# A change to a kernel

A Trainium2 kernel in raw Bass. Each change is traced through the code before it is run; then its result is given, and at the end why.

## The inputs

From the reference program:

~~~python
kernel_name = 'mk_metaformer_d2_conv_nchw1024_r4_d5f992'
~~~

The reference program's inputs, by name, type and shape:

~~~text
x: float32 [4, 256, 24, 24]
L0_conv_global_token: float32 [1, 1, 64]
L0_conv_in_proj_w: float32 [256, 64]
L0_conv_conv_w: float32 [128, 4]
L0_conv_conv_b: float32 [128]
L0_conv_x_proj_w: float32 [36, 128]
L0_conv_dt_proj_w: float32 [128, 4]
L0_conv_dt_proj_b: float32 [128]
L0_conv_A_log: float32 [128, 16]
L0_conv_D: float32 [128]
L0_conv_out_proj_w: float32 [64, 128]
L0_ffn_gate_w: float32 [8, 256]
L0_ffn_w1: float32 [8, 1024, 256]
L0_ffn_w2: float32 [8, 256, 1024]
L1_conv_global_token: float32 [1, 1, 64]
L1_conv_in_proj_w: float32 [256, 64]
L1_conv_conv_w: float32 [128, 4]
L1_conv_conv_b: float32 [128]
L1_conv_x_proj_w: float32 [36, 128]
L1_conv_dt_proj_w: float32 [128, 4]
L1_conv_dt_proj_b: float32 [128]
L1_conv_A_log: float32 [128, 16]
L1_conv_D: float32 [128]
L1_conv_out_proj_w: float32 [64, 128]
L1_ffn_gate_w: float32 [8, 256]
L1_ffn_w13_weight: float32 [8, 1024, 256]
L1_ffn_w2_weight: float32 [8, 256, 512]
~~~

## The kernel

This version passes the check below. Parts that the changes do not touch are left out, as marked.

~~~python
from contextlib import ExitStack, contextmanager
import concourse.bass as bass
from concourse import mybir
F32 = mybir.dt.float32
BF16 = mybir.dt.bfloat16
U32 = mybir.dt.uint32
ALU = mybir.AluOpType
ACT = mybir.ActivationFunctionType
AX = mybir.AxisListType.X
P = 128
BATCH, SIDE = 4, 24
PIX = SIDE * SIDE
TOK = BATCH * PIX
ROWS = 4
PT = ROWS * SIDE
T = 4 * PT
NT = TOK // PT
TPB = PIX // PT
N = 16
TAPS = 4
E = 8
Q = 4
QW = P // Q
QR = Q + 1
DA_RING = 3
PAD = 2
IMG = PAD + 2 * PIX
EXP_LN, SILU = "natural_log_exp_and_others", "silu_and_others"
PACK = {}
_at = 0
for _name, _w in (("in_u", 5 * P), ("taps", 5 * P), ("in_z", 2 * P), ("bc", Q * QR), ("brep", Q * P), ("out", 2 * P), ("conv_b", 1), ("dt_b", 1), ("D", 1),
                  ("A", N), ("tok", 1), ("xdt", 128), ("dtw", 128)):
    PACK[_name] = (_at, _at + _w)
    _at += _w
PACKW = _at
@contextmanager
def semaphores(nc):
    made = []
    def new(name):
        made.append(nc.alloc_semaphore(name))
        return made[-1]
    yield new
    nc.clear_and_free_semaphores(made)
    nc.all_engine_barrier()
def wait(eng, sem, count):
    if isinstance(count, int) and count <= 0:
        return
    eng.wait_ge(sem, count)
def tile_pairs(eng, body):
    body(0)
    with eng.Fori(1, NT // 2 - 1) as p:
        body(p)
    body(NT // 2 - 1)
class Norm:
    def __init__(self, nc, m, L, ctx, new, eps, bank, ready, tok=None):
        self.nc, self.m, self.eps, self.bank, self.ready, self.tok = nc, m, eps, bank, ready, tok
        self.NB = 2 * BATCH if tok else 6
        self.W = TOK // self.NB
        self.IN = SIDE if tok else P
        self.sem = {k: new(f"{L}_{k}") for k in ("mean", "cent", "sq", "var", "ln", "rstd", "norm")}
        self.sq = ctx.enter_context(nc.sbuf_tensor(f"{L}_sq", [P, 2, 2, self.W], F32))
        self.rs = ctx.enter_context(nc.sbuf_tensor(f"{L}_rs", [P, 3, self.W], F32))
        self.steps = self.NB + 2
    def block_of(self, q):
        W = self.W
        if self.tok:
            a = (q // 2) * IMG + PAD + (q % 2) * 2 * W
            return self.m["Xn"][:, a:a + 2 * W].rearrange("p (h i w) -> p i h w", i=2, w=SIDE)
        return self.m["Xn"][:, q * 2 * W:(q + 1) * 2 * W].rearrange("p (g i t) -> p i g t", i=2, t=P)
    def rows(self, v):
        return v.rearrange("p (h w) -> p h w", w=self.IN)
    def both(self, v):
        return self.rows(v).unsqueeze(1).to_broadcast([P, 2, self.W // self.IN, self.IN])
    def mean_ps(self, q):
        return self.m["ps"][:, self.bank + q % 2, 0:self.W]
    def var_ps(self, q):
        return self.m["ps"][:, self.bank + 2 + q % 2, 0:self.W]
    def tensor(self, pe, q):
        nc, sem, W, ones = self.nc, self.sem, self.W, self.m["ones_c"]
# ... lines 80 to 93 left out
    def vector_heads(self, dve):
        if self.tok:
            tok, tok_in = self.tok
            dve.wait_ge(tok_in, 16)
            for b in range(BATCH):
                self.nc.vector.memset(self.m["Xn"][:, b * IMG:b * IMG + 1], 0.0)
                self.nc.vector.tensor_copy(self.m["Xn"][:, b * IMG + 1:b * IMG + PAD], tok)
    def vector(self, dve, q):
        nc, sem, W = self.nc, self.sem, self.W
        if q < self.NB:
            self.ready(dve, q)
            dve.wait_ge(sem["mean"], q + 1)
            nc.vector.tensor_tensor(self.block_of(q), self.m["X"][:, :, q * W:(q + 1) * W].rearrange(
                "p i (h w) -> p i h w", w=self.IN), self.both(self.mean_ps(q)), ALU.subtract).then_inc(sem["cent"], 1)
        if q > 1:
            b = q - 2
            dve.wait_ge(sem["rstd"], b + 1)
            nc.vector.tensor_tensor(self.block_of(b), self.block_of(b), self.both(self.rs[:, b % 3, :]), ALU.mult
                                    ).then_inc(sem["norm"], 1)
    def scalar(self, act, q):
        nc, sem, rs = self.nc, self.sem, self.rs
# ... lines 115 to 120 left out
        if 0 < q <= self.NB:
# ... lines 122 to 126 left out
            nc.scalar.activation(rs[:, b % 3, :], rs[:, b % 3, :], ACT.Exp, scale=-0.5).then_inc(sem["rstd"], 1)
def layer_norm(nc, m, L, eps, tok=None, loads=(), x_in=None, settled=()):
    def ready(eng, q):
        if x_in and q % 2 == 0:
            eng.wait_ge(x_in[q // 2], 16)
    with ExitStack() as ctx:
# ... lines 133 to 135 left out
        def _(sp):
            for dst, src, s in loads:
                sp.dma_start(dst, src).then_inc(s, 16)
            for s in settled:
                sp.wait_ge(s, 16)
        @block.tensor
        def _(pe):
            for q in range(norm.steps):
                norm.tensor(pe, q)
        @block.vector
        def _(dve):
            norm.vector_heads(dve)
            for q in range(norm.steps):
                norm.vector(dve, q)
        @block.scalar
        def _(act):
            nc.scalar.preload_act_table_set(EXP_LN)
            for q in range(norm.steps):
                norm.scalar(act, q)
def softplus_heads(nc, act, sem, s, ps, bias, k):
    def absolute():
        nc.scalar.activation(s["a"], ps, ACT.Abs, bias=bias).then_inc(sem["abs"], 1)
    def relu():
        nc.scalar.activation(s["r"], ps, ACT.Relu, bias=bias).then_inc(sem["relu"], 1)
    def decayed():
        act.wait_ge(sem["abs"], k + 1)
        nc.scalar.activation(s["e"], s["a"], ACT.Exp, scale=-1.0).then_inc(sem["e"], 1)
    def plus_one():
        act.wait_ge(sem["e"], k + 1)
        nc.scalar.activation(s["f"], s["e"], ACT.Identity, bias=1.0).then_inc(sem["f"], 1)
    def minus_one():
        act.wait_ge(sem["f"], k + 1)
        nc.scalar.activation(s["g"], s["f"], ACT.Identity, bias=-1.0).then_inc(sem["g"], 1)
    def log():
        act.wait_ge(sem["f"], k + 1)
        nc.scalar.activation(s["l"], s["f"], ACT.Ln).then_inc(sem["l"], 1)
    return absolute, relu, decayed, plus_one, minus_one, log
def mamba(nc, m, L, wp):
    X, Xn, ps, ident, same = m["X"], m["Xn"], m["ps"], m["ident"], m["same"]
    def par(name, rows=P):
        a, b = PACK[name]
        return wp[0:rows, a:b]
# ... lines 178 to 180 left out
    FOLDS = ((0, 1, 0), (1, 1, 1), (2, 0, 0), (3, 0, 1), (4, 0, 2))
    with ExitStack() as ctx:
        new = ctx.enter_context(semaphores(nc))
        def sb(name, shape, dt=F32):
            return ctx.enter_context(nc.sbuf_tensor(f"{L}_{name}", shape, dt))
        sem = {k: new(f"{L}_{k}") for k in
               ("u_in z_in u zs bc dt_in bc_out abs relu e f g l lost dt dt_out w b dbu dbu_p da scan carry hc skip y yz out "
                "res").split()}
        tsem = {k: new(f"{L}_tok_{k}") for k in ("abs", "relu", "e", "f", "g", "l", "sum", "w")}
        s_tok, s_fold, s_negA = new(f"{L}_tok"), new(f"{L}_fold"), new(f"{L}_negA")
        s_cb_row = [new(f"{L}_cb_stored{r}") for r in range(2)]
        s_dw_row = [new(f"{L}_dw_stored{r}") for r in range(2)]
        s_cb = [new(f"{L}_cb_spread{r}") for r in range(2)]
        s_dw = [new(f"{L}_dw_spread{r}") for r in range(2)]
        fold = sb("fold", [P, 5, P])
        diagD = sb("diagD", [P, P])
        negA = sb("negA", [P, 2, N])
        w_dt = sb("w_dt", [P, P])
        carry = sb("carry", [P, 2, N])
        tok = sb("tok", [P, 16])
        ln_one = sb("ln_one", [P, 2])
        u = sb("u", [P, 2, T])
        zs = sb("zs", [P, 2, T])
        sp = {k: sb("sp_" + k, [P, T]) for k in "arefgl"}
        bc = sb("bc", [P, T])
        dw = sb("dw", [P, 2, T])
        cbq = sb("cbq", [P, 2, QR, T])
        dwq = sb("dwq", [P, 2, Q, 2, T])
        dbu = sb("dbu", [P, 6, T])
        dbp = sb("dbp", [P, Q, T])
        h = sb("h", [P, N, T])
        hc = sb("hc", [P, 2 * Q, T])
        yz = sb("yz", [P, T])
        cb_rows, dw_rows = m["cb_rows"], m["dw_rows"]
        def bank(k, w=T):
            return ps[:, k, 0:w]
        def da(r, c):
            return bank((r * N + c) % DA_RING)
        def b_ps(r, k):
            return bank(3 + (r + k) % 2)
        y_ps, ua_ps, zb_ps = bank(5), bank(6), bank(7)
        def js(v):
            return v.rearrange("p (s j) -> p j s", j=2)
        def column(t, img, back):
            return Xn[:, bass.ds(t * (T // 2) + img * PAD + (PAD - back), T // 2)]
        def spread(v):
            return v.unsqueeze(1).to_broadcast([P, 2, T])
        block = ctx.enter_context(nc.Block())
        @block.tensor
        def _(pe):
            def u_in(t, img, which):
                if 0 in which:
                    wait(pe, sem["w"], t)
                    wait(pe, sem["dt_out"], t)
                for k in which:
                    g, j, back = FOLDS[k]
                    mm = nc.tensor.matmul(ua_ps[:, j * (T // 2):(j + 1) * (T // 2)], fold[:, g, :],
                                          column(t, img, back), start=(k in (0, 2)), stop=(k in (1, 4)))
                if 4 in which:
                    mm.then_inc(sem["u_in"], 1)
            def z_in(t, img):
                for j in range(2):
                    mm = nc.tensor.matmul(zb_ps[:, j * (T // 2):(j + 1) * (T // 2)], w_z[:, j, :],
                                          column(t, img, 0), start=True, stop=True)
                mm.then_inc(sem["z_in"], 1)
            def project_bc(t, r):
                pe.wait_ge(sem["u"], t + 1)
                nc.tensor.matmul(zb_ps[0:Q * QR, :], par("bc"), u[:, r, :], start=True, stop=True).then_inc(sem["bc"], 1)
            def project_dt(t, r):
                pe.wait_ge(sem["u"], t + 1)
                nc.tensor.matmul(ua_ps, w_dt[:], u[:, r, :], start=True, stop=True).then_inc(sem["dt_in"], 1)
            def add_relu(t):
                pe.wait_ge(sem["relu"], t + 1)
                nc.tensor.matmul(ua_ps, ident[:], sp["r"][:], start=True, stop=False)
            def add_log(t):
                pe.wait_ge(sem["l"], t + 1)
                nc.tensor.matmul(ua_ps, ident[:], sp["l"][:], start=False, stop=False)
                pe.wait_ge(sem["lost"], t + 1)
                nc.tensor.matmul(ua_ps, ident[:], sp["a"][:], start=False, stop=True).then_inc(sem["dt"], 1)
            def spread_b(t, r, k):
                wait(pe, sem["dbu"], 6 * t + 2 * k - 2)
                nc.tensor.matmul(b_ps(r, k), w_b[:, k, :], u[:, r, :], start=True, stop=True).then_inc(sem["b"], 1)
            def skip(t, r):
                wait(pe, sem["yz"], t)
                nc.tensor.matmul(y_ps, diagD[:], u[:, r, :], start=True, stop=False
                                 ).then_inc(sem["skip"], 1)
            def sum_y(t, r, k):
                pe.wait_ge(sem["hc"], Q * t + k + 1)
                for g in range(Q):
                    mm = nc.tensor.matmul(y_ps[g * QW:(g + 1) * QW, :], same[:, 0:QW], hc[:, (k % 2) * Q + g, :],
                                          start=False, stop=(k == Q - 1))
                mm.then_inc(sem["y"], 1)
            def project_out(t):
                pe.wait_ge(sem["yz"], t + 1)
                for j in range(2):
                    mm = nc.tensor.matmul(zb_ps[:, 0:T // 2], w_out[:, j, :], js(yz[:])[:, j, :],
                                          start=(j == 0), stop=(j == 1))
                mm.then_inc(sem["out"], 1)
            nc.tensor.matmul(bank(0, P), par("xdt", 4), par("dtw", 4), start=True, stop=True).then_inc(s_tok, 1)
            pe.wait_ge(s_fold, 2)
            nc.tensor.matmul(bank(1, 1), fold[:, 0, :], par("tok"), start=True, stop=True).then_inc(s_tok, 1)
            u_in(0, 0, range(5))
            z_in(0, 0)
            pe.wait_ge(s_tok, 4)
# ... lines 285 to 288 left out
            for k in range(Q):
                nc.tensor.matmul(ps[:, 5, k:k + 1], w_b[:, k, :], tok[:, 0:1], start=True, stop=True)
            add_relu(0)
            add_log(0)
            u_in(1, 0, range(5))
            project_dt(1, 1)
            pe.wait_ge(sem["bc_out"], 1)
            project_bc(1, 1)
            spread_b(0, 0, 0)
            pe.wait_ge(tsem["w"], 1)
            mm = nc.tensor.matmul(ps[:, 5, Q:2 * Q], same[:, 0:P], tok[:, 12:16], start=True, stop=True)
            mm.then_inc(s_tok, 1)
            spread_b(0, 0, 1)
            pe.wait_ge(s_tok, 7)
            def tile(t, r, img1, img2, more):
                first = isinstance(t, int) and t == 0
                if more:
                    add_relu(t + 1)
                    add_log(t + 1)
                    pe.wait_ge(sem["bc_out"], t + 2)
                    wait(pe, sem["res"], t - 1)
                    z_in(t + 1, img1)
                if not first:
                    sum_y(t - 1, 1 - r, Q - 1)
                if more == 2:
                    u_in(t + 2, img2, range(5))
                spread_b(t, r, 2)
                skip(t, r)
                sum_y(t, r, 0)
                if more:
                    spread_b(t + 1, 1 - r, 0)
                if more == 2:
                    project_dt(t + 2, r)
                    pe.wait_ge(sem["zs"], t + 2)
                    project_bc(t + 2, r)
                sum_y(t, r, 1)
                if not first:
                    if more == 2:
                        pe.wait_ge(sem["bc_out"], t + 3)
                    elif more:
                        pe.wait_ge(sem["zs"], t + 2)
                    else:
                        pe.wait_ge(sem["res"], t - 1)
                    project_out(t - 1)
                if more:
                    spread_b(t + 1, 1 - r, 1)
                sum_y(t, r, 2)
            def pair(p):
                last = isinstance(p, int) and p == NT // 2 - 1
                tile(2 * p, 0, p // (TPB // 2), (p + 1) // (TPB // 2), 1 if last else 2)
                tile(2 * p + 1, 1, (p + 1) // (TPB // 2), (p + 1) // (TPB // 2), 0 if last else 2)
            tile_pairs(pe, pair)
            sum_y(NT - 1, 1, Q - 1)
            pe.wait_ge(sem["res"], NT - 1)
            project_out(NT - 1)
        @block.scalar
        def _(act):
            heads = {k: v[:] for k, v in sp.items()}
            def silu_u(t, r):
                act.wait_ge(sem["u_in"], t + 1)
                wait(act, sem["skip"], t - 1)
                nc.scalar.activation(js(u[:, r, :]), ua_ps.rearrange("p (j s) -> p j s", j=2), ACT.Silu,
                                     bias=par("conv_b")).then_inc(sem["u"], 1)
            def silu_z(t, r):
                act.wait_ge(sem["z_in"], t + 1)
                wait(act, sem["yz"], t - 1)
                nc.scalar.activation(js(zs[:, r, :]), zb_ps.rearrange("p (j s) -> p j s", j=2), ACT.Silu
                                     ).then_inc(sem["zs"], 1)
            def take_bc(t, before):
                act.wait_ge(sem["bc"], t + 1)
                for s, count in before:
                    wait(act, s, count)
                nc.scalar.copy(bc[0:Q * QR, :], zb_ps[0:Q * QR, :]).then_inc(sem["bc_out"], 1)
            def take_dt(t, before):
                act.wait_ge(sem["dt"], t + 1)
                for s, count in before:
                    wait(act, s, count)
                nc.scalar.activation(dw[:, 0, :], ua_ps, ACT.Identity, bias=ln_one[:, 1:2]).then_inc(sem["dt_out"], 1)
            def steps(t):
                return softplus_heads(nc, act, sem, heads, ua_ps, par("dt_b"), t)
            def dt_head(t):
                act.wait_ge(sem["dt_in"], t + 1)
                wait(act, sem["dt"], t)
                steps(t)[0]()
                steps(t)[1]()
            def decay(t, r, p, c):
                at = r * N + c
                if c == 0:
                    act.wait_ge(s_dw[r], 64 * (p + 1))
                if at < DA_RING:
                    wait(act, sem["scan"], 2 * N * p + (-1, 0, -2)[at])
                else:
                    act.wait_ge(sem["scan"], 2 * N * p + at - DA_RING + 1)
                nc.scalar.activation(da(r, c), dwq[:, r, c % Q, 0, :], ACT.Exp, scale=negA[:, 0, c:c + 1]
                                     ).then_inc(sem["da"], 1)
            nc.scalar.preload_act_table_set(EXP_LN)
            nc.scalar.activation(negA[:, 1, :], par("A"), ACT.Exp).then_inc(s_negA, 1)
# ... lines 386 to 412 left out
            for step in steps(1)[2:]:
                step()
            take_bc(1, [(s_cb_row[0], 16)])
            act.wait_ge(s_negA, 4)
            def tile(t, r, p, more):
                for c in range(N):
                    decay(t, r, p, c)
                    if c == 2 and more:
                        take_dt(t + 1, [(s_dw_row[r], 16 * (p + 1))])
                    if c == 7 and more:
                        nc.scalar.preload_act_table_set(SILU)
                        silu_z(t + 1, 1 - r)
                        if more == 2:
                            silu_u(t + 2, r)
                        nc.scalar.preload_act_table_set(EXP_LN)
                    if more != 2:
                        continue
                    if c == 10:
                        dt_head(t + 2)
                    if c == 11:
                        steps(t + 2)[2]()
                        take_bc(t + 2, [(s_cb_row[1 - r], 16 * (p + 1 + r))])
                    if c == 12:
                        steps(t + 2)[3]()
                    if c == 13:
                        steps(t + 2)[4]()
                        steps(t + 2)[5]()
            def pair(p):
                last = isinstance(p, int) and p == NT // 2 - 1
                tile(2 * p, 0, p, 1 if last else 2)
                tile(2 * p + 1, 1, p, 0 if last else 2)
            tile_pairs(act, pair)
        @block.vector
        def _(dve):
            def times_b(t, r, p, k, i):
                dve.wait_ge(sem["b"], 3 * t + k + 1)
                if k == 0 and i == 0:
                    dve.wait_ge(s_dw[r], 64 * (p + 1))
                q = 2 * k + i
                if q >= 3:
                    dve.wait_ge(sem["scan"], t * N + 2 * q - 4)
                else:
                    wait(dve, sem["scan"], (t - 1) * N + 2 * q + 8)
                at = 2 * (q % 3)
                nc.vector.tensor_tensor(dbu[:, at:at + 2, :], dwq[:, r, 2 * i:2 * i + 2, 1, :], spread(b_ps(r, k)),
                                        ALU.mult).then_inc(sem["dbu"], 1)
            def scan(t, c, slot):
                k, g = c // Q, c % Q
                dve.wait_ge(sem["da"], t * N + c + 1)
                if k < Q - 1:
                    dve.wait_ge(sem["dbu"], 6 * t + c // 2 + 1)
                else:
                    dve.wait_ge(sem["dbu_p"], 2 * t + g // 2 + 1)
                wait(dve, sem["hc"], Q * (t - 1) + k + 1)
                first = h[:, c, T - 1:T] if slot is None else carry[:, slot, c:c + 1] if isinstance(slot, int) \
                    else carry[:, bass.ds(slot, 1), c:c + 1].rearrange("p a n -> p (a n)")
                nc.vector.tensor_tensor_scan(h[:, c, :], da(t % 2 if isinstance(t, int) else int(slot is None), c),
                                             dbu[:, c % 6, :] if k < Q - 1 else dbp[:, g, :], first, ALU.mult, ALU.add
                                             ).then_inc(sem["scan"], 1)
            def times_u(t, r, before):
                dve.wait_ge(sem["dt_out"], t + 1)
                for s, count in before:
                    wait(dve, s, count)
                nc.vector.scalar_tensor_tensor(out=dw[:, 1, :], in0=ua_ps, scalar=ln_one[:, 1:2], in1=u[:, r, :],
                                               op0=ALU.add, op1=ALU.mult).then_inc(sem["w"], 1)
            def gate(t, r):
                dve.wait_ge(sem["y"], Q * t + Q)
                dve.wait_ge(sem["zs"], t + 1)
                wait(dve, sem["out"], t)
                nc.vector.tensor_tensor(yz[:], zs[:, r, :], y_ps, ALU.mult).then_inc(sem["yz"], 1)
            def residual(t):
                dve.wait_ge(sem["out"], t + 1)
                x = X[:, :, bass.ds(t * PT, PT)].rearrange("p i (h w) -> p i h w", w=SIDE)
                nc.vector.tensor_tensor(x, x, zb_ps[:, 0:T // 2].rearrange("p (h i w) -> p i h w", i=2, w=SIDE), ALU.add
                                        ).then_inc(sem["res"], 1)
            nc.vector.tensor_tensor(fold[:].rearrange("p g d -> p (g d)"), par("in_u"), par("taps"), ALU.mult
                                    ).then_inc(s_fold, 1)
            nc.vector.tensor_scalar(diagD[:], ident[:], par("D"), None, ALU.mult).then_inc(s_fold, 1)
            times_u(0, 0, ())
            dve.wait_ge(s_tok, 6)
            nc.vector.tensor_tensor(carry[:, 1, :].rearrange("p (k g) -> p k g", k=Q),
                                    m["ones"][:, 0:N].rearrange("p (k g) -> p k g", k=Q),
                                    ps[:, 5, 0:Q].unsqueeze(2).to_broadcast([P, Q, Q]), ALU.mult).then_inc(sem["carry"], 1)
            dve.wait_ge(sem["carry"], 1)
            nc.vector.tensor_tensor(carry[:, 0, :].rearrange("p (k g) -> p k g", k=Q),
                                    carry[:, 1, :].rearrange("p (k g) -> p k g", k=Q),
                                    ps[:, 5, Q:2 * Q].unsqueeze(1).to_broadcast([P, Q, Q]), ALU.mult).then_inc(s_tok, 1)
            times_b(0, 0, 0, 0, 0)
            dve.wait_ge(s_tok, 7)
            def tile(t, r, p, slot, last):
                for j in range(N // 2):
                    k, i = (j + 1) // 2, (j + 1) % 2
                    if k < Q - 1:
                        times_b(t, r, p, k, i)
                    elif j == N // 2 - 1 and not last:
                        times_b(t + 1, 1 - r, p + r, 0, 0)
                    scan(t, 2 * j, slot)
                    scan(t, 2 * j + 1, slot)
                    if j == 1 and not last:
                        times_u(t + 1, 1 - r, [(s_dw_row[r], 16 * (p + 1))])
                    if not (isinstance(t, int) and t == 0):
                        if j == 2:
                            gate(t - 1, 1 - r)
                        if j == 6:
                            residual(t - 1)
            def pair(p):
                tile(2 * p, 0, p, (p % (TPB // 2) + 1) // 2, False)
                last = isinstance(p, int) and p == NT // 2 - 1
                tile(2 * p + 1, 1, p, None, last)
                if not last:
                    dve.wait_ge(sem["scan"], (2 * p + 2) * N)
                    nc.vector.tensor_copy(carry[:, 1, :], h[:, :, T - 1]).then_inc(sem["carry"], 1)
                    dve.wait_ge(sem["carry"], p + 2)
            tile_pairs(dve, pair)
            gate(NT - 1, 1)
            residual(NT - 1)
        @block.gpsimd
        def _(pool):
            def lost(t):
                pool.wait_ge(sem["g"], t + 1)
                nc.gpsimd.tensor_tensor(sp["a"][:], sp["e"][:], sp["g"][:], ALU.subtract).then_inc(sem["lost"], 1)
            def times_c(t, r, p, k):
                if k == 0:
                    pool.wait_ge(s_cb[r], 64 * (p + 1))
                wait(pool, sem["y"], Q * t + k - 1)
                pool.wait_ge(sem["scan"], t * N + Q * k + Q)
                at = (k % 2) * Q
                nc.gpsimd.tensor_tensor(hc[:, at:at + Q, :], h[:, Q * k:Q * k + Q, :],
                                        cbq[:, r, k, :].unsqueeze(1).to_broadcast([P, Q, T]), ALU.mult
                                        ).then_inc(sem["hc"], 1)
            def times_b(t, r, p, i):
                if i == 0:
                    pool.wait_ge(s_cb[r], 64 * (p + 1))
                    pool.wait_ge(s_dw[r], 64 * (p + 1))
                    wait(pool, sem["scan"], t * N)
                nc.gpsimd.tensor_tensor(dbp[:, 2 * i:2 * i + 2, :], dwq[:, r, 2 * i:2 * i + 2, 1, :],
                                        spread(cbq[:, r, Q, :]), ALU.mult).then_inc(sem["dbu_p"], 1)
            lost(0)
            lost(1)
            q = {k: tok[:, 2 + i:3 + i] for i, k in enumerate("arefgl")}
            pool.wait_ge(tsem["g"], 1)
            nc.gpsimd.tensor_tensor(q["a"], q["e"], q["g"], ALU.subtract).then_inc(tsem["sum"], 1)
            pool.wait_ge(tsem["l"], 1)
            pool.wait_ge(s_negA, 4)
            nc.gpsimd.tensor_tensor(tok[:, 10:11], q["l"], ln_one[:, 1:2], ALU.add).then_inc(tsem["sum"], 1)
            pool.wait_ge(tsem["sum"], 2)
            nc.gpsimd.tensor_tensor(q["e"], q["a"], tok[:, 10:11], ALU.add).then_inc(tsem["sum"], 1)
            pool.wait_ge(tsem["relu"], 1)
            pool.wait_ge(tsem["sum"], 3)
            nc.gpsimd.tensor_tensor(tok[:, 8:9], q["e"], q["r"], ALU.add).then_inc(tsem["sum"], 1)
            pool.wait_ge(tsem["sum"], 4)
            nc.gpsimd.tensor_tensor(tok[:, 9:10], tok[:, 8:9], tok[:, 0:1], ALU.mult).then_inc(tsem["sum"], 1)
            pool.wait_ge(tsem["sum"], 5)
            nc.gpsimd.tensor_tensor(tok[:, 12:16], tok[:, 9:10].to_broadcast([P, Q]), same[:, P:P + Q], ALU.mult
                                    ).then_inc(tsem["w"], 1)
            def tile(t, r, p, last):
                for k in range(Q):
                    times_c(t, r, p, k)
                    if k < 2:
                        times_b(t, r, p, k)
                    if k == 2 and not last:
                        lost(t + 2)
            def pair(p):
                last = isinstance(p, int) and p == NT // 2 - 1
                tile(2 * p, 0, p, last)
                tile(2 * p + 1, 1, p, last)
            tile_pairs(pool, pair)
        @block.sync
        def _(sp_):
            def count(v):
                return v if isinstance(v, int) else sp_.to_reg(v)
            def send(t, r, p):
                gone, there = count(64 * p), count(16 * (p + 1))
                bc_out, dt_out, w = count(t + 1), count(t + 1), count(t + 1)
                decayed, driven, mixed, driven_p = count((t - 1) * N), count((t - 1) * 6), count((t - 1) * Q), count((t - 1) * 2)
                sp_.wait_ge(sem["bc_out"], bc_out)
                wait(sp_, s_cb[r], gone)
                sp_.dma_start(cb_rows[r].rearrange("n (k t) -> (n k) t", t=T), bc[0:Q * QR, :]).then_inc(s_cb_row[r], 16)
                sp_.wait_ge(sem["dt_out"], dt_out)
                sp_.wait_ge(sem["w"], w)
                wait(sp_, s_dw[r], gone)
                sp_.dma_start(dw_rows[r], dw[:].rearrange("p x t -> p (x t)")).then_inc(s_dw_row[r], 16)
                sp_.wait_ge(s_dw_row[r], there)
                wait(sp_, sem["da"], decayed)
                wait(sp_, sem["dbu"], driven)
                wait(sp_, sem["dbu_p"], driven_p)
# ... lines 599 to 601 left out
                sp_.wait_ge(s_cb_row[r], there)
                wait(sp_, sem["hc"], mixed)
                for n in range(Q):
                    sp_.dma_start(cbq[n * QW:(n + 1) * QW, r].rearrange("p k t -> p (k t)"),
                                  cb_rows[r, n].unsqueeze(0).to_broadcast([QW, QR * T])).then_inc(s_cb[r], 16)
            def pair(p):
                send(2 * p, 0, p)
                send(2 * p + 1, 1, p)
            tile_pairs(sp_, pair)
TS = 128
KT = (2 * TOK + E * (TS - 1)) // TS
NQ = TOK // P
D = 256
KD = (KT + 1) // 2
class Chain:
    def __init__(self, eng, sem):
        self.eng, self.sem, self.n = eng, sem, 0
    def __call__(self, ins):
        self.n += 1
        ins.then_inc(self.sem, 1)
        self.eng.wait_ge(self.sem, self.n)
def route(nc, m, L, gate, grouped):
    ps, iota = m["ps"], m["iota"]
    Xn = m["Xn"][:, 0:2 * TOK].rearrange("p (q i t) -> p q i t", i=2, t=P)
    rows = m["Xn"][:, 0:2 * TOK].rearrange("p (q d) -> p q d", d=D)
    with ExitStack() as ctx:
        new = ctx.enter_context(semaphores(nc))
        def sb(name, shape, dt=F32):
            return ctx.enter_context(nc.sbuf_tensor(f"{L}_{name}", shape, dt))
        sem = {k: new(f"{L}_{k}") for k in
               "turned rows_a rows_d expo ask_e marks rank chain match map".split()}
# ... lines 633 to 641 left out
        tef = sb("tef", [P, 2 * KD])
        slot = sb("slot", [P, 2, NQ], U32)
        part = sb("part", [P, 2, 2, NQ], U32)
        partf = sb("partf", [P, 2, 2 * NQ])
# ... lines 646 to 651 left out
        def per_token(v):
            return v.unsqueeze(2).to_broadcast([P, NQ, E])
        def per_expert(v):
            return v.unsqueeze(1).to_broadcast([P, NQ, E])
        flat = "p q e -> p (q e)"
        def made(q):
            return ps[:, 1 + q % 4, 0:2 * (P + E)].rearrange("p (i c) -> p i c", i=2)
# ... lines 659 to 677 left out
        def _(act):
            for q in range(0, NQ, 2):
                act.wait_ge(sem["turned"], q + 1)
                nc.scalar.copy(lg2[:, :, q, :], made(q)[:, :, P:P + E])
                nc.scalar.copy(rows[:, q, :].rearrange("p (i t) -> p i t", i=2), made(q)[:, :, 0:P]
                               ).then_inc(sem["rows_a"], 1)
            act.wait_ge(sem["ask_e"], 1)
            if grouped:
                nc.scalar.activation(sc[:], sc[:], ACT.Exp).then_inc(sem["expo"], 1)
            else:
                nc.scalar.activation(one[:, 1, :], one[:, 0, :], ACT.Exp).then_inc(sem["expo"], 1)
        @block.vector
        def _(dve):
# ... lines 691 to 699 left out
            def top(values):
                for q in range(NQ):
                    ins = nc.vector.max(mx[:, q, :], values[:, q, :])
                link(ins)
                for q in range(NQ):
                    ins = nc.vector.max_index(ix[:, q, :], mx[:, q, :], values[:, q, :])
                link(ins)
                link(nc.vector.tensor_copy(ixf[:], ix[:]))
            if not grouped:
                top(lg)
                nc.vector.tensor_tensor(one[:, 0, :], mx[:, :, 1], mx[:, :, 0], ALU.subtract).then_inc(sem["ask_e"], 1)
# ... lines 711 to 749 left out
            K = TOK // TS
# ... lines 751 to 779 left out
            nc.vector.tensor_tensor(who[:, :, 0, :], at_k[:], iota[:, 1:C2 + 1].unsqueeze(2).to_broadcast([P, C2, KT]), ALU.mult)
            nc.vector.tensor_scalar(who[:, :, 1, :], at_k[:], m["row"][:], None, ALU.mult).then_inc(sem["match"], 1)
            dve.wait_ge(sem["map"], 1)
            link(nc.vector.tensor_copy(back[:, 3, :], ps[:, 7, KT:2 * KT]))
# ... lines 784 to 794 left out
        def _(sp):
            G = 6
            for q in range(0, NQ, G):
                sp.wait_ge(sem["rows_a"], (q + G) // 2)
                sp.wait_ge(sem["rows_d"], (q + G) // 2)
                sp.dma_start(m["tok_rows"][q * P:(q + G) * P, :].rearrange("(q p) d -> p q d", p=P), rows[:, q:q + G, :]
                             ).then_inc(s_sent, 16)
            sp.wait_ge(s_sent, 16 * (NQ // G))
def experts(nc, m, L, w1, w2, loaded, F, gated):
    ps, ident = m["ps"], m["ident"]
    FB = F // P
    HB = FB // 2 if gated else FB
    BF = 4
    NBH = FB // BF
    NBK = 2 * NBH
    AB = 1 if gated else NBH
    with ExitStack() as ctx:
        new = ctx.enter_context(semaphores(nc))
        def sb(name, shape, dt=F32):
            return ctx.enter_context(nc.sbuf_tensor(f"{L}_{name}", shape, dt))
        def sems(name, n=2):
            return [new(f"{L}_{name}{k}") for k in range(n)]
        s_x, s_y = sems("x"), sems("y")
        sem = {k: new(f"{L}_{k}") for k in
               "turned xt staged hid act up out yev take give".split()}
# ... lines 820 to 828 left out
        def tiles(k):
            return KT % 2 if isinstance(k, int) and k == KD - 1 and KT % 2 else 2
        def loop(eng, body):
            body(0, 0)
            body(1, 1)
            with eng.Fori(1, (KD - 1) // 2) as p:
                body(2 * p, 0)
                body(2 * p + 1, 1)
            for k in range(2 * ((KD - 1) // 2), KD):
                body(k, k % 2)
        def times(k, r):
            return k // 2 + 1 if isinstance(k, int) else (k - r) // 2 + 1
        @block.gpsimd
        def _(pool):
            def carry_wait(name, step, r):
                nc.gpsimd.tensor_tensor(done[name][:, step, r:r + 1], m["ones"][:, 0:1], m["ones"][:, 1:2], ALU.mult)
            def index(name, k, r):
                copy, n = rows_of[name], tiles(k)
                src = m[name][:, bass.ds(2 * k, n)]
                carry_wait(name, 0, r)
                nc.gpsimd.tensor_copy(copy[:, r, 0:n], src).then_inc(sem[name], 1)
                pool.wait_ge(sem[name], k + 1)
                carry_wait(name, 1, r)
                return [bass.IndirectOffsetOnAxis(ap=copy[:, r, h:h + 1], axis=0) for h in range(n)]
            def load(k, r):
                wait(pool, sem["turned"], k - 1)
                for h, rows in enumerate(index("take", k, r)):
                    nc.gpsimd.indirect_dma_start(out=xr[:, r, h, :], out_offset=None, in_=m["tok_rows"], in_offset=rows).then_inc(s_x[r], 16)
            def store(k, r):
                pool.wait_ge(sem["yev"], k + 1)
                for h, rows in enumerate(index("give", k, r)):
                    nc.gpsimd.indirect_dma_start(out=m["ys"], out_offset=rows, in_=yt[:, r, h, :],
                                                 in_offset=None).then_inc(s_y[r], 16)
            load(0, 0)
            load(1, 1)
# ... lines 864 to 875 left out
            def turn(k, r):
                pe.wait_ge(s_x[r], 32 * (times(k, r) - 1) + 16 * tiles(k))
                wait(pe, sem["xt"], k)
                for h in range(tiles(k)):
                    for i in range(2):
                        mm = nc.tensor.transpose(ps[:, 6, (2 * i + h) * P:(2 * i + h + 1) * P],
                                                 xr[:, r, h, i * P:(i + 1) * P], ident[:])
                mm.then_inc(sem["turned"], 1)
# ... lines 884 to 919 left out
        def _(act):
            def body(k, r):
                wait(act, sem["out"], k - 1)
                for h in range(tiles(k)):
                    for b in range(AB):
                        act.wait_ge(sem["hid"], k * NBK + h * NBH + b + 1)
                        dst = (gl if gated else hT)[:, r, h, BF * b:BF * (b + 1), :].rearrange("p b t -> p (b t)")
                        nc.scalar.activation(dst, ps[:, h * NBH + b, :], ACT.Silu if gated else ACT.Gelu
                                             ).then_inc(sem["act"], 1)
            loop(act, body)
        @block.vector
        def _(dve):
            def move_x(k, r):
                dve.wait_ge(sem["turned"], k + 1)
                wait(dve, sem["hid"], (k - 1) * NBK)
                nc.vector.tensor_copy(xT[:, r].rearrange("p i h t -> p (i h t)"), ps[:, 6, :]
                                      ).then_inc(sem["xt"], 1)
            def stage(k, h):
                e = dve.value_load(m["tile_e"][0:1, bass.ds(2 * k + h, 1)], min_val=0, max_val=E - 1)
                wait(dve, sem["hid"], (k - 1) * NBK + (h + 1) * NBH)
                nc.vector.tensor_copy(w1_t[:, h].rearrange("p i f -> p (i f)"),
                                      w1[:, bass.ds(e, 1)].rearrange("p e i f -> p (e i f)")).then_inc(sem["staged"], 1)
            def body(k, r):
                n = tiles(k)
# ... lines 944 to 968 left out
LATE_P, LATE_D, LATE_A = 0, 1, 2
def combine(nc, m, L, out=None, then=None):
    X, ps = m["X"], m["ps"]
    NB, G = 4, 6
    with ExitStack() as ctx:
        new = ctx.enter_context(semaphores(nc))
        got = ctx.enter_context(nc.sbuf_tensor(f"{L}_got", [P, NB, 2, D], F32))
        mix = ctx.enter_context(nc.sbuf_tensor(f"{L}_mix", [P, NB, 2, D], F32))
        s_got = [new(f"{L}_got{k}") for k in range(NB)]
        s_out = new(f"{L}_stored")
        sem = {k: new(f"{L}_{k}") for k in "scaled mixed turned added".split()}
        def groups(q):
            return -(-(q + 1) * norm.W // P)
        def ready(eng, q):
            eng.wait_ge(sem["added"], groups(q))
# ... lines 984 to 987 left out
        def after(g, late):
            return [q for q in range(norm.steps) if min(groups(q) + late, NQ) == g] if norm else []
        block = ctx.enter_context(nc.Block())
        @block.sync
        def _(sp):
            for dst, src, s in loads:
                sp.dma_start(dst, src).then_inc(s, 16)
            ys = m["ys"][0:2 * TOK, :].rearrange("(s q p) d -> q p s d", s=2, p=P)
            for q in range(NQ):
                wait(sp, sem["mixed"], q - NB + 1)
                sp.dma_start(got[:, q % NB, :, :], ys[q]).then_inc(s_got[q % NB], 16)
            if out is not None:
                for q in range(0, NQ, G):
                    sp.wait_ge(sem["added"], q + G)
                    sp.dma_start(out[:, :, q * P:(q + G) * P], X[:, :, q * P:(q + G) * P]).then_inc(s_out, 16)
                sp.wait_ge(s_out, 16 * (NQ // G))
        @block.scalar
        def _(act):
            if norm:
                nc.scalar.preload_act_table_set(EXP_LN)
            for q in range(NQ + 1):
                if q < NQ:
                    act.wait_ge(s_got[q % NB], 16 * (q // NB + 1))
                    wait(act, sem["mixed"], q - NB + 1)
                    nc.scalar.activation(mix[:, q % NB, 0, :], got[:, q % NB, 0, :], ACT.Copy,
                                         scale=m["p01"][:, 0, q:q + 1]).then_inc(sem["scaled"], 1)
                for n in after(q, LATE_A):
                    norm.scalar(act, n)
# ... lines 1016 to 1035 left out
        def _(pe):
            for q in range(NQ + 1):
                if q < NQ:
                    pe.wait_ge(sem["mixed"], q + 1)
                    wait(pe, sem["added"], q - 3)
                    for i in range(2):
                        mm = nc.tensor.transpose(ps[:, q % 4, i * P:(i + 1) * P], mix[:, q % NB, 1, i * P:(i + 1) * P],
                                                 m["ident"][:])
                    mm.then_inc(sem["turned"], 1)
                for n in after(q, LATE_P):
                    norm.tensor(pe, n)
def program(nc, inputs, out):
    with ExitStack() as ctx:
        def sb(name, shape, dt=F32):
            return ctx.enter_context(nc.sbuf_tensor(name, shape, dt))
        m = {
            "ps": ctx.enter_context(nc.psum_tensor("ps", [P, 8, 512], F32)),
# ... lines 1053 to 1066 left out
            "tok_rows": nc.dram_tensor("tok_rows", (TOK, D), F32, kind="Internal").ap(),
            "cb_rows": nc.dram_tensor("cb_rows", (2, Q, QR * T), F32, kind="Internal").ap(),
            "dw_rows": nc.dram_tensor("dw_rows", (2, P, 2 * T), F32, kind="Internal").ap(),
            "ys": nc.dram_tensor("results", (2 * TOK + KT * TS, D), F32, kind="Internal").ap(),
        }
        gates = sb("gates", [P, 2, 2, P + E])
        s_const = {k: ctx.enter_context(nc.semaphore(f"const_{k}")) for k in
                   "ident same tri iota gate0 gate1 row spare".split()}
        s_x = [ctx.enter_context(nc.semaphore(f"x{k}")) for k in range(BATCH)]
        s_pack = [ctx.enter_context(nc.semaphore(f"pack{k}")) for k in range(2)]
        s_one = ctx.enter_context(nc.semaphore("one"))
        with nc.Block() as block:
            @block.vector
            def _(eng):
                nc.vector.memset(m["ones"][:], 1.0).then_inc(s_one, 1)
                nc.vector.memset(m["ones_c"][:], 1.0 / 256).then_inc(s_one, 1)
        a, b = PACK["tok"]
        stack = ExitStack()
        wp = stack.enter_context(nc.sbuf_tensor("L0_wp", [P, PACKW], F32))
# ... lines 1086 to 1093 left out
        for layer, gated in enumerate((False, True)):
            mamba(nc, m, f"L{layer}", wp)
            stack.close()
            F = 1024
            HB = F // P // (2 if gated else 1)
            with semaphores(nc) as new, nc.sbuf_tensor(f"L{layer}_w1", [P, E, 2, F], F32) as w1, \
                    nc.sbuf_tensor(f"L{layer}_w2", [P, E, HB, D], F32) as w2:
# ... lines 1101 to 1106 left out
            if layer == 0:
                wp = stack.enter_context(nc.sbuf_tensor("L1_wp", [P, PACKW], F32))
# ... lines 1109 to 1111 left out
def pack(np, g):
    a = np.zeros((P, PACKW), np.float32)
    def put(name, v, r0=0, c0=0):
        a[r0:r0 + v.shape[0], PACK[name][0] + c0:PACK[name][0] + c0 + v.shape[1]] = v
    in_t = g("in_proj_w").T
    for k, taps in enumerate(((2, 3), (0, 1), (3, None), (1, 2), (None, 0))):
        for j, tap in enumerate(taps):
            if tap is not None:
                put("in_u", in_t[:, :P], 64 * j, P * k)
                put("taps", np.tile(g("conv_w")[:, tap], (64, 1)), 64 * j, P * k)
# ... lines 1122 to 1135 left out
def host_arrays(np, inputs):
# ... lines 1137 to 1141 left out
    arrays["same"] = np.concatenate([np.tile(np.eye(QW), (Q, Q)), np.repeat(np.eye(Q), QW, 0)], 1).astype(np.float32)
    arrays["tri"] = np.triu(np.ones((P, P), np.float32), 1)
    arrays["iota"] = np.tile(np.arange(P, dtype=np.float32), (P, 1))
    arrays["row"] = np.arange(P, dtype=np.float32).reshape(P, 1)
    arrays["spare"] = arrays["row"] + np.arange(KT, dtype=np.float32) * np.float32(TS) + np.float32(2 * TOK + P)
    def chans_first(w):
        w = w.reshape(w.shape[:-1] + (64, 2, 2))
        n = w.ndim
        return np.ascontiguousarray(w.transpose(tuple(range(n - 4)) + (n - 1, n - 3, n - 2, n - 4)))
# ... lines 1151 to 1158 left out
def kernel(**inputs):
# ... lines 1160 to 1164 left out
    aps = {k: nc.dram_tensor(f"in_{k}", a.shape, mybir.dt.from_np(a.dtype), kind="ExternalInput").ap()
           for k, a in arrays.items()}
    out = nc.dram_tensor("out", (P, 2, TOK), F32, kind="ExternalOutput").ap()
# ... lines 1168 to 1172 left out
~~~

## The check

Each version is built for the chip and then run in the instruction-level simulator with its race detector on. The run must end, and the outputs must be finite and agree with the reference within bounds. A version can fail by a data race, a semaphore race, a deadlock, NaN or inf, wrong values, a read of memory that it has not written, or a refusal by the build. The simulator fills memory that was never written with NaN and refuses most reads of bytes that still belong to an earlier tile.

## Change 1, to the kernel above

~~~diff
--- before.py
+++ after.py
@@ -23,6 +23,7 @@
 QW = P // Q
 QR = Q + 1
 DA_RING = 3
+SILU_AT = 6
 PAD = 2
 IMG = PAD + 2 * PIX
 EXP_LN, SILU = "natural_log_exp_and_others", "silu_and_others"
@@ -196,7 +197,7 @@
         diagD = sb("diagD", [P, P])
         negA = sb("negA", [P, 2, N])
         w_dt = sb("w_dt", [P, P])
-        carry = sb("carry", [P, 2, N])
+        carry = sb("carry", [P, N])
         tok = sb("tok", [P, 16])
         ln_one = sb("ln_one", [P, 2])
         u = sb("u", [P, 2, T])
@@ -208,7 +209,7 @@
         dwq = sb("dwq", [P, 2, Q, 2, T])
         dbu = sb("dbu", [P, 6, T])
         dbp = sb("dbp", [P, Q, T])
-        h = sb("h", [P, N, T])
+        h = sb("h", [P, N, T + 1])
         hc = sb("hc", [P, 2 * Q, T])
         yz = sb("yz", [P, T])
         cb_rows, dw_rows = m["cb_rows"], m["dw_rows"]
@@ -299,28 +300,28 @@
             mm = nc.tensor.matmul(ps[:, 5, Q:2 * Q], same[:, 0:P], tok[:, 12:16], start=True, stop=True)
             mm.then_inc(s_tok, 1)
             spread_b(0, 0, 1)
+            add_relu(1)
+            add_log(1)
             pe.wait_ge(s_tok, 7)
             def tile(t, r, img1, img2, more):
                 first = isinstance(t, int) and t == 0
+                spread_b(t, r, 2)
+                if more == 2:
+                    u_in(t + 2, img2, range(5))
+                if not first:
+                    sum_y(t - 1, 1 - r, Q - 1)
                 if more:
-                    add_relu(t + 1)
-                    add_log(t + 1)
                     pe.wait_ge(sem["bc_out"], t + 2)
                     wait(pe, sem["res"], t - 1)
                     z_in(t + 1, img1)
-                if not first:
-                    sum_y(t - 1, 1 - r, Q - 1)
-                if more == 2:
-                    u_in(t + 2, img2, range(5))
-                spread_b(t, r, 2)
                 skip(t, r)
-                sum_y(t, r, 0)
-                if more:
-                    spread_b(t + 1, 1 - r, 0)
                 if more == 2:
                     project_dt(t + 2, r)
                     pe.wait_ge(sem["zs"], t + 2)
                     project_bc(t + 2, r)
+                sum_y(t, r, 0)
+                if more:
+                    spread_b(t + 1, 1 - r, 0)
                 sum_y(t, r, 1)
                 if not first:
                     if more == 2:
@@ -333,6 +334,9 @@
                 if more:
                     spread_b(t + 1, 1 - r, 1)
                 sum_y(t, r, 2)
+                if more == 2:
+                    add_relu(t + 2)
+                    add_log(t + 2)
             def pair(p):
                 last = isinstance(p, int) and p == NT // 2 - 1
                 tile(2 * p, 0, p // (TPB // 2), (p + 1) // (TPB // 2), 1 if last else 2)
@@ -419,7 +423,7 @@
                     decay(t, r, p, c)
                     if c == 2 and more:
                         take_dt(t + 1, [(s_dw_row[r], 16 * (p + 1))])
-                    if c == 7 and more:
+                    if c == SILU_AT and more:
                         nc.scalar.preload_act_table_set(SILU)
                         silu_z(t + 1, 1 - r)
                         if more == 2:
@@ -464,13 +468,13 @@
                 else:
                     dve.wait_ge(sem["dbu_p"], 2 * t + g // 2 + 1)
                 wait(dve, sem["hc"], Q * (t - 1) + k + 1)
-                first = h[:, c, T - 1:T] if slot is None else carry[:, slot, c:c + 1] if isinstance(slot, int) \
-                    else carry[:, bass.ds(slot, 1), c:c + 1].rearrange("p a n -> p (a n)")
-                nc.vector.tensor_tensor_scan(h[:, c, :], da(t % 2 if isinstance(t, int) else int(slot is None), c),
+                first = h[:, c, T - 1:T] if slot is None else h[:, c, T - slot:T - slot + 1] if isinstance(slot, int) \
+                    else h[:, c, bass.ds(T - slot, 1)]
+                nc.vector.tensor_tensor_scan(h[:, c, 0:T], da(t % 2 if isinstance(t, int) else int(slot is None), c),
                                              dbu[:, c % 6, :] if k < Q - 1 else dbp[:, g, :], first, ALU.mult, ALU.add
                                              ).then_inc(sem["scan"], 1)
             def times_u(t, r, before):
-                dve.wait_ge(sem["dt_out"], t + 1)
+                dve.wait_ge(sem["dt"], t + 1)
                 for s, count in before:
                     wait(dve, s, count)
                 nc.vector.scalar_tensor_tensor(out=dw[:, 1, :], in0=ua_ps, scalar=ln_one[:, 1:2], in1=u[:, r, :],
@@ -490,12 +494,12 @@
             nc.vector.tensor_scalar(diagD[:], ident[:], par("D"), None, ALU.mult).then_inc(s_fold, 1)
             times_u(0, 0, ())
             dve.wait_ge(s_tok, 6)
-            nc.vector.tensor_tensor(carry[:, 1, :].rearrange("p (k g) -> p k g", k=Q),
+            nc.vector.tensor_tensor(carry[:].rearrange("p (k g) -> p k g", k=Q),
                                     m["ones"][:, 0:N].rearrange("p (k g) -> p k g", k=Q),
                                     ps[:, 5, 0:Q].unsqueeze(2).to_broadcast([P, Q, Q]), ALU.mult).then_inc(sem["carry"], 1)
             dve.wait_ge(sem["carry"], 1)
-            nc.vector.tensor_tensor(carry[:, 0, :].rearrange("p (k g) -> p k g", k=Q),
-                                    carry[:, 1, :].rearrange("p (k g) -> p k g", k=Q),
+            nc.vector.tensor_tensor(h[:, :, T].rearrange("p (k g) -> p k g", k=Q),
+                                    carry[:].rearrange("p (k g) -> p k g", k=Q),
                                     ps[:, 5, Q:2 * Q].unsqueeze(1).to_broadcast([P, Q, Q]), ALU.mult).then_inc(s_tok, 1)
             times_b(0, 0, 0, 0, 0)
             dve.wait_ge(s_tok, 7)
@@ -506,12 +510,12 @@
                         times_b(t, r, p, k, i)
                     elif j == N // 2 - 1 and not last:
                         times_b(t + 1, 1 - r, p + r, 0, 0)
+                    if j == 0 and not last:
+                        times_u(t + 1, 1 - r, [(s_dw_row[r], 16 * (p + 1))])
                     scan(t, 2 * j, slot)
                     scan(t, 2 * j + 1, slot)
-                    if j == 1 and not last:
-                        times_u(t + 1, 1 - r, [(s_dw_row[r], 16 * (p + 1))])
                     if not (isinstance(t, int) and t == 0):
-                        if j == 2:
+                        if j == 1:
                             gate(t - 1, 1 - r)
                         if j == 6:
                             residual(t - 1)
@@ -519,10 +523,6 @@
                 tile(2 * p, 0, p, (p % (TPB // 2) + 1) // 2, False)
                 last = isinstance(p, int) and p == NT // 2 - 1
                 tile(2 * p + 1, 1, p, None, last)
-                if not last:
-                    dve.wait_ge(sem["scan"], (2 * p + 2) * N)
-                    nc.vector.tensor_copy(carry[:, 1, :], h[:, :, T - 1]).then_inc(sem["carry"], 1)
-                    dve.wait_ge(sem["carry"], p + 2)
             tile_pairs(dve, pair)
             gate(NT - 1, 1)
             residual(NT - 1)
@@ -537,7 +537,7 @@
                 wait(pool, sem["y"], Q * t + k - 1)
                 pool.wait_ge(sem["scan"], t * N + Q * k + Q)
                 at = (k % 2) * Q
-                nc.gpsimd.tensor_tensor(hc[:, at:at + Q, :], h[:, Q * k:Q * k + Q, :],
+                nc.gpsimd.tensor_tensor(hc[:, at:at + Q, :], h[:, Q * k:Q * k + Q, 0:T],
                                         cbq[:, r, k, :].unsqueeze(1).to_broadcast([P, Q, T]), ALU.mult
                                         ).then_inc(sem["hc"], 1)
             def times_b(t, r, p, i):
~~~

### Trace

1. Hunks in order.
   - `SILU_AT = 6` is added.
   - `carry` shrinks from [P,2,N] to [P,N]; `h` grows to [P,N,T+1].
   - PE: `add_relu(1)`/`add_log(1)` join the prologue. In `tile`, `spread_b(t,r,2)`, `u_in(t+2)` and `sum_y(t-1,..,3)` come first, then `z_in(t+1)`. `project_dt`/`project_bc` precede `sum_y(t,r,0)`. `add_relu(t+2)`/`add_log(t+2)` close the tile (banks 3 to 7).
   - ACT: the silu group moves from c=7 to c=6.
   - DVE: `scan` takes its initial value from column T or T-1 of `h`. `times_u` waits on `dt` instead of `dt_out` and moves to j=0; `gate` moves to j=1. The end-of-pair carry copy and its waits go.
   - Pool: `h[..., 0:T]` is read.

2. Space: 16 extra fp32 in `h` and 16 fewer in `carry` give a net change of 0 bytes per partition.

3. Initial state. TPB=6, so slot is `(p % 3 + 1)//2`: p=0 gives 0, p=1 gives 1, p=2 gives 1, p=11 gives 1. Slot 0 reads `h[:, c, T]`; slot 1 reads column T-1, which tile 2p-1 left. Column T is written once by the prologue product that increments `s_tok`, and `dve.wait_ge(s_tok, 7)` precedes the scans. Scans write `0:T` and never touch it. Row-major steps stay inside a partition. `bass.ds(T - slot, 1)` needs an int minus an expression; no printed line decides that operator.

4. Does the removed `scan` wait leave column T-1 unfinished? Scan (2p,0) waits `hc >= Q(t-1)+1`. That needs `times_c(t-1,..,0)`, which waits for scan (t-1)N+4. For c=15, `hc >= Q(t-1)+4` needs scan tN. Each read therefore follows its writer's completion, and the Pool read is finished too. Closed. No printed line waits for a later `carry` count.

5. PE prologue. `add_relu(1)` writes bank 6 after relu reaches 2. `add_log(1)` needs l=2 and lost=2. Pool runs `lost(1)` before the token chain that yields `tsem["w"]`, which PE has already awaited. ACT issues `steps(1)[2:]` before `take_bc(1)`, whose producer `project_bc(1,1)` is already issued. No cycle in the printed lines; part of this ACT block is left out.

6. Middle tile t=4, r=0, p=2. `spread_b(4,0,2)` waits dbu 26, met at DVE j=0. `u_in(6)` waits w=6 and dt_out=6. w=6 is `times_u(5)`, DVE j=0, needing dt=6 (end of PE tile 3) and `s_dw_row[0] >= 48`, from send(4). dt_out=6 is `take_dt(5)` after ACT c=2; decays 0 to 2 wait scan 63, 64, 62, all of earlier tiles. Then `sum_y(3,1,3)` needs hc=16, hence scan 64. `gate(3)` at j=1 needs y=16, zs=4, out=3, all reachable. `z_in(5)` needs bc_out=6, res=3. `skip(4)` needs yz=4. ACT c=6 needs scan 68, which scan j=1 gives before the gate. `silu_u(6)` needs u_in=7 and skip=5. `project_dt(6)` then needs u=7. No cycle.

7. Rest of that tile. `sum_y(4,0,0)` needs hc=17. Pool `times_c(4,..,2)` needs y=17, given by that sum. `lost(6)` needs g=7, ACT c=13, whose decay needs scan 75. `add_log(6)` needs l=7, lost=7, and comes after `sum_y(4,0,2)`, so Pool is not held. The residual at j=6 needs out=4; `project_out(3)` waits bc_out=7 at ACT c=11, which needs scan 73. Reachable.

8. Last tiles. Tile 21 has more=2 and adds relu/log for 23. Tile 22 has more=1 and skips both. Tile 23 has more=0. The count of `dt` reaches 24. `times_u(23)` in tile 22 waits dt=24. Closed.

9. Reused buffers. `b_ps`: `spread_b(t,2)` waits 6t+2, both products of k=0 in the same bank. `spread_b(t+1,0)` waits 6t+4 and `spread_b(t+1,1)` waits 6t+6. Correct. `dw[:,1]` is rewritten after `s_dw_row[r]`. `sp` a, r, l are rewritten by `dt_head(t+2)` after dt t+2. Bank 7 keeps the order z_in, silu_z, project_bc, take_bc, project_out, residual. `yz` is rewritten after out=t-1.

10. `times_u(0,0,())` reads `ln_one` and formerly had `take_dt`'s completion in front. Now it has dt=1, which passes through ACT's Ln of tile 0. Whether `ln_one` is written before that Ln is in the left-out part of the ACT block, so this stays undecided.

11. Bank 6 readers. Old: `dve.wait_ge(sem["dt_out"], t + 1)`, so DVE read `ua_ps` only after ACT's `activation(dw[:, 0, :], ua_ps, ...)` had completed. New: `times_u` waits `dt >= t+1`, and `take_dt` waits `act.wait_ge(sem["dt"], t + 1)`. Does another wait order them? For tile 5 in tile 4, ACT passes decays 0 to 2 on scans 63, 64, 62 and then `s_dw_row[0] >= 48`, none from w=6. DVE has `times_b(4,0,2,0,1)`, then dt=6 and the same row count, none from dt_out=6. PE's `u_in(6)` waits for both, which protects against overwriting but not one reader from the other. The two are unordered.

12. Can they coincide? After scan 64, ACT has decays 1 and 2 of 384 elements each, at about 0.83 ns per element plus a fixed cost, roughly 1 µs. DVE has one 768-element product at about one element per 0.96 GHz cycle, also near 1 µs, then `times_u`. Both read bank 6 on all four quadrants around the same time. The Trainium skill's PSUM page says any two different engines on one bank and quadrant collide, ScalarE read with VectorE read included, with wrong data and an error. Reading the same bytes is no exception. The old wait was exactly the separation needed.

13. Forecast: the sequencing, state column and buffer reuse hold. The outstanding fault is the unordered ACT and DVE reading of bank 6, present on every tile, starting with `times_u(0)` against `take_dt(0)`. A PSUM bank conflict is the expected first failure. The remaining doubt is whether the detector counts two reads; if it does not, the riskiest new access, the read of `h[:, c, T]`, is closed by `s_tok` 7 and the version would pass.

Verdict before the run: it fails with a data race (chance of passing: 39 in 100).

### Result

The version failed with a data race.

~~~text
PsumBankConflict: PSUM bank conflict (core 0): Activation READ(ps) and the earlier DVE READ(ps) both use PSUM bank 6, partitions 0-31, and nothing orders them: the earlier instruction is DVE instruction #29 and engine Activation is only synchronized with DVE instructions through #28.
Prior Instruction I-1205 : DVE TensorScalarPtr wait:S[L0_dt]>=1 out=[dt.float32@L0_dw_set+384:[[768, 128], [1, 384]]] in=[dt.float32@ps_set+3072:[[4096, 128], [1, 384]], dt.float32@L0_ln_one_set+1:[[2, 128], [1, 1]], dt.float32@L0_u_set:[[768, 128], [1, 384]]] op0=AluOpType.add reverse0=False op1=AluOpType.mult reverse1=False apply_transpose=False is_tensor_scalar_addr=False is_scalar_tensor_tensor=True is_tensor_tensor_scan=False negate_second_output=False  update:S[L0_w]++1
Current Instruction I-772 : ACT Activation wait:S[L0_dt]>=1 out=[dt.float32@L0_dw_set:[[768, 128], [1, 384]]] in=[dt.float32@ps_set+3072:[[4096, 128], [1, 384]], dt.float32@L0_ln_one_set+1:[[2, 128], [1, 1]], 1, 0] func=ActivationFunctionType.Identity  update:S[L0_dt_out]++1
~~~

## Trying a fix

Step 11 found this fault: with `dt >= 1`, I-1205 (`times_u(0)`) and I-772 (`take_dt(0)`) read PSUM bank 6 unordered; Activation knows DVE only through #28, not #29. A repair must order these readers; `dt_out`, incremented by `take_dt`, does so and implies `dt`.

~~~diff
--- before.py
+++ after.py
@@ -475,5 +475,5 @@
                                              ).then_inc(sem["scan"], 1)
             def times_u(t, r, before):
-                dve.wait_ge(sem["dt"], t + 1)
+                dve.wait_ge(sem["dt_out"], t + 1)
                 for s, count in before:
                     wait(dve, s, count)
~~~

DVE now reads bank 6 only after ACT's read. The new risk is a deadlock at j=0: `times_u(t+1)` needs `take_dt(t+1)`, but that follows decays 0 to 2, whose scan counts belong to earlier tiles, and the row store both already await. `dt` for that tile comes from the preceding PE tile or prologue. No buffer grows. A later fault, hidden by this stop, in the moved gate or state column is the remaining doubt. Chance of passing: 90 in 100.

The patched version passed the check.

The passing run confirms that the restored wait orders the two reads of bank 6 and that neither a deadlock nor a hidden second fault appeared; the patched version was not run on a chip. The patch cures the fault and gives up only the overlap that waiting on `dt` allowed. A wait on `w` in `take_dt` would give the opposite order, untried here. The other hunks passed together, so none is proven alone. The call of `take_dt(0)` stands in a left-out part of the ACT block, so for the first pair the try rests on the message, which shows it as I-772, and on the run.

## Why change 1 failed

The rule comes from the message and the Trainium skill's PSUM page: two different engines must not access one bank and quadrant at the same time, and the page measured a ScalarE read against a VectorE read raising the error, mostly with wrong data. Before the change, the `dt_out` wait kept them apart, and in the printed lines it was alone in this for the reported pair. In the later tiles `times_u(t + 1)` also stood behind `scan(t, 3)`, which waits for a `da` count that ACT raises only behind `take_dt(t + 1)`; the move to j=0 took that second order away. A chip would be harmed when the reads overlap, likely here since one increment releases both.

The trace in hindsight. Step 11 decided it by finding that neither reader waits on the other, and step 12 supplied the rule that two reads collide; both hold. Step 13 named the first pair exactly, `times_u(0)` against `take_dt(0)`. Step 9 errs in a detail that decides nothing: `dt_head` rewrites only `a` and `r`; `l` is rewritten at c=13, later on ACT and so behind the same wait.

The result settles step 13's doubt: the checker does count two reads. Steps 5 and 10 rested partly on left-out ACT lines, and step 3 left an operator undecided. The patched version keeps the new state column and passes, which clears the operator. The patched version does not answer the `ln_one` question under the wait on `dt`, because it waits on `dt_out` again; the failing run did execute that read (I-1205), and its report names only bank 6.

To carry over. When a wait is moved from one reader's completion semaphore to the producer's, check whether both readers sit on different engines in the same PSUM bank and quadrant: the old wait may have been the only thing separating two reads.
